# A change to a kernel

A Trainium2 kernel in raw Bass. Each change is traced through the code before it is run; then its result is given, and at the end why.

## The inputs

From the reference program:

~~~python
kernel_name = 'mk_conv_preact_d4_conv_nchw16_02b452'
~~~

The reference program's inputs, by name, type and shape:

~~~text
x: float32 [4, 16, 512, 512]
L0_conv_blk1_w1: float32 [1, 3, 5, 5]
L0_conv_blk1_b1: float32 [1]
L0_conv_blk1_w2: float32 [1, 3, 5, 5]
L0_conv_blk1_b2: float32 [1]
L0_conv_blk1_w3: float32 [1, 3, 5, 5]
L0_conv_blk1_b3: float32 [1]
L0_conv_blk1_a: float32 []
L0_conv_blk1_b: float32 []
L0_conv_blk1_c: float32 []
L0_conv_blk2_w1: float32 [1, 3, 5, 5]
L0_conv_blk2_b1: float32 [1]
L0_conv_blk2_w2: float32 [1, 3, 5, 5]
L0_conv_blk2_b2: float32 [1]
L0_conv_blk2_w3: float32 [1, 3, 5, 5]
L0_conv_blk2_b3: float32 [1]
L0_conv_blk2_a: float32 []
L0_conv_blk2_b: float32 []
L0_conv_blk2_c: float32 []
L1_conv_weight_int8: float32 [16, 16, 3, 3]
L1_conv_scale_weight: float32 [16]
L1_conv_bias: float32 [16]
L3_conv_w_real: float32 [16, 16, 3, 3]
L3_conv_w_imag: float32 [16, 16, 3, 3]
L3_conv_b_real: float32 [16]
L3_conv_b_imag: float32 [16]
~~~

## The kernel

This version passes the check below. Parts that the changes do not touch are left out, as marked.

~~~python
from contextlib import ExitStack
from dataclasses import dataclass
import numpy as np
import concourse.bass as bass
from concourse import mybir
F32 = mybir.dt.float32
F16 = mybir.dt.float16
ALU = mybir.AluOpType
ACT = mybir.ActivationFunctionType
AX = mybir.AxisListType
NB, NC, NH, NW = 4, 16, 512, 512
PAD = 8
PW = NW + 2 * PAD
RW = 2 * PW
CP = 32 * RW
VP = 2 * CP
# ... lines 17 to 25 left out
def constants():
# ... lines 27 to 57 left out
        r, ch = p // 16, p % 16
# ... lines 59 to 107 left out
    for c8 in range(8):
        hcs[:, c8, :, c8:24:8] = np.stack([np.ones((128, 4)), np.cos(th * h), np.sin(th * h)], 2)
        for m in range(3):
            for half in range(2):
                summed[8 * m + c8::32, half, 16 * m + 8 * half + c8] = 1
# ... lines 113 to 123 left out
        self.sem, self.n = sem, 0
# ... lines 125 to 135 left out
class Kernel:
    def __init__(self, nc, top, a, k, out):
        self.nc, self.top, self.a, self.k, self.out = nc, top, a, k, out
        self.x = a["x"]
        self.xs = nc.dram_tensor("xs", (NB, NC // 2 + 1, 16, 2, 32, RW), F16).ap()
        self.ys = nc.dram_tensor("ys", (NB, NC // 2 + 1, 16, 2, 32, RW), F16).ap()
# ... lines 142 to 168 left out
    def sem(self, name):
        return self.top.enter_context(self.nc.semaphore(name))
# ... lines 171 to 173 left out
        self.sem = sem
# ... lines 175 to 202 left out
    v.wait_ge(s_pe, base + 1)
    ch.step(v, v.tensor_scalar(K.mean[:, 0:n], psum[:, 0:n], 1.0 / 128, None, ALU.mult))
    ch.step(v, v.tensor_tensor(d, mv[:, :, 0], K.mean[:, 0:n], ALU.subtract))
    ch.step(v, v.tensor_tensor(d, d, d, ALU.mult))
    marks.append(ch.step(v, v.tensor_tensor(d, d, mv[:, :, 1], ALU.add)))
    v.wait_ge(s_pe, base + 2)
    ch.step(v, v.tensor_scalar(K.f_t[1][:, 0:n], psum[:, 0:n], 1.0 / 128, None, ALU.mult))
    return marks
def spread_p(p, ch_sem, marks, K, mv, psum, n, s_pe):
    p.wait_ge(ch_sem, marks[0])
    p.matmul(psum[:, 0:n], K.ones[:, :], mv[:, :, 0], start=True, stop=True).then_inc(s_pe, 1)
    p.wait_ge(ch_sem, marks[1])
    p.matmul(psum[:, 0:n], K.ones[:, :], K.f_t[0][:, 0:n], start=True, stop=True).then_inc(s_pe, 1)
def own(v, ch, K, dst, tab, tmp):
    mine = K.pt[:, 8:16]
    each = bass.AP(tensor=mine.tensor, offset=mine.offset, ap=[list(mine.ap[0]), [0, NB], [1, 8]])
    tv = tmp[:, 0:32].rearrange("p (b g) -> p b g", g=8)
    ch.step(v, v.tensor_tensor(tv, tab[:, 0:32].rearrange("p (b g) -> p b g", g=8), each, ALU.mult))
    ch.step(v, v.tensor_reduce(dst, tv, AX.X, ALU.add))
def layer0(K):
    nc, a, k, top = K.nc, K.a, K.k, K.top
    sb, ps, sem = K.sb, K.ps, K.sem
    xs, ys, x, x1 = K.xs, K.ys, K.x, K.x1
    f_t, rstd, ones, pt = K.f_t, K.rstd, K.ones, K.pt
    cscale, cbias, wq, swq, gm, vm, sv, blhs = K.cscale, K.cbias, K.wq, K.swq, K.gm, K.vm, K.sv, K.blhs
    NU = NB * 16
    NG = 8 * NB
    with ExitStack() as ctx:
        xin = [sb(ctx, f"a_x{i}", [128, 2, 2048], F32) for i in range(2)]
        h = sb(ctx, "a_hl", [128, 8, 2, PW], F16)
        wc = [sb(ctx, f"wc{i}", [128, 2, 2, 3, 9, 32], F16) for i in range(2)]
        ast = sb(ctx, "a_st", [128, 8, 6], F32)
        am = sb(ctx, "a_mv", [128, 1, 2], F32)
        amm = sb(ctx, "a_mr", [128, 2], F32)
        ap = ps(ctx, "a_p", [128, 512])
        rep = sb(ctx, "rep", [16, 128], F32)
        w16 = sb(ctx, "w16", [16, 3, 144], F32)
        rp = sb(ctx, "rp", [128, 3, 144], F32)
        qf = sb(ctx, "qf", [128, 3, 128], F32)
        ur = sb(ctx, "ur", [128, 6, 16, 3], F32)
        ui = sb(ctx, "ui", [128, 6, 16, 3], F32)
        vf = sb(ctx, "vf", [48, 6, 48], F32)
        c2b = sb(ctx, "c2b", [128, 16], F32)
        tfb = sb(ctx, "tfb", [128, 288], F32)
        tt_ = [sb(ctx, f"c_t{i}", [128, 512], F32) for i in range(3)]
        chs = sb(ctx, "w_chs", [128, 2, 2, 64], F32)
        mw = [sb(ctx, f"w_mw{i}", [128, 2, n], F32) for i, n in enumerate((48, 80))]
        mwh = [sb(ctx, f"w_mwh{i}", [128, 2, n], F16) for i, n in enumerate((48, 80))]
        wt = [sb(ctx, f"w_wt{i}", [128, 1792], F16) for i in range(2)]
        yt = [sb(ctx, f"c_y{i}", [128, 4, 2, PW], F16) for i in range(2)]
        st = sb(ctx, "c_st", [128, 8, 6], F32)
        win = [sb(ctx, "c_w0", [128, 16, RW], F16)]
        with ExitStack() as inner:
            sel = sb(inner, "sel", [96, 3, 32, 128], F16)
            emb = sb(inner, "emb", [15, 3, 96], F32)
            tri = sb(inner, "tri", [96, 3], F32)
            wd = sb(inner, "wd", [15, 2, 3, 5], F32)
            we = sb(inner, "we", [15, 2, 3, 9], F32)
            pv = sb(inner, "pv", [128, 2, 8], F32)
            cc = sb(inner, "cc", [96, 2, 9], F32)
            cp = sb(inner, "cp", [96, 3, 2, 9], F16)
            cch = sb(inner, "cch", [96, 18], F16)
            c2 = sb(inner, "c2", [128, 32], F32)
            s0 = sb(inner, "s0", [128, 2, 2], F32)
            p1 = ps(inner, "p1", [128, 512])
            p3 = ps(inner, "p3", [128, 3, 2, 512])
        win.append(sb(ctx, "c_w1", [128, 16, RW], F16))
        pp = ps(ctx, "c_p", [128, 4, 512])
        pq = ap[:, 16:512]
# ... lines 272 to 279 stand in the diff
        c_pe, c_act, c_hi, c_lo, c_pad, c_bn, c_mm, c_ag = (sem("c_" + n) for n in ("pe", "act", "hi", "lo", "pad", "bn", "mm", "ag"))
        w_c, w_f, w_t, w_sel, w_hi = (sem("w_" + n) for n in ("c", "f", "t", "sel", "hi"))
        w_td = [sem(f"w_td{i}") for i in range(2)]
        ch = Chain(a_v)
        mark = {}
        def place(u):
# ... lines 286 to 294 stand in the diff
        def pair(b, g, slot=0, bk=0):
            return ((b * 9 + g) * 16 * 2 + slot) * CP + bk * RW
        def n_xs(i):
            return 16 * sum(2 + (r % 8 in (0, 7)) for r in range(i))
# ... lines 299 to 305 stand in the diff
            return xin[u % 2][:, 0, :].rearrange("p (g w) -> p g w", w=NW)
        def views(i):
            xr = xin[i % 2][:, :, :].rearrange("p c (r w) -> p c r w", w=NW)
            if i == 1:
                return [(xr[:, c], yt[c][:, :, 0, PAD:PAD + NW], yt[c][:, :, 1, PAD:PAD + NW]) for c in range(2)]
            return [(xr, *(h[:, :, l, PAD:PAD + NW].rearrange("p (c r) w -> p c r w", c=2) for l in range(2)))]
        def halves_of(i):
            return yt if i == 1 else [h[:, 4 * c:4 * c + 4] for c in range(2)]
        def wide(blk, z, var):
            if z is None:
                return p3[:, var, :, 0:288].rearrange("p h (c b d) -> p b d h c", b=2, d=9)[:, blk]
            return wc[0][:, blk, z, var].rearrange("p d (h c) -> p d h c", h=2)
        pads = [(slice(0, PAD), slice(2 * PAD, PAD, -1)), (slice(PAD + NW, PW), slice(PW - PAD - 2, PW - 2 * PAD - 2, -1))]
        d0 = f_t[0][:, 0:1]
        ve, sq, r0, t0 = (z[:, 0:1] for z in f_t[2:6])
        with nc.Block() as block:
            @block.vector
            def _(v):
                def v0(i):
                    v.wait_ge(a_ld[i % 2], 128 * (i // 2 + 1))
                    for j in range(8):
                        v.bn_stats(ast[:, j, :], xin[i % 2][:, j // 4, 512 * (j % 4):512 * (j % 4) + 512]).then_inc(a_bn, 1)
                    v.wait_ge(a_bn, 8 * (i + 1))
                    mark["m", i] = ch.step(v, v.bn_aggr(am[:, 0, :], ast[:, :, :].rearrange("p a b -> p (a b)")))
                def v1(i):
                    v.wait_ge(a_p, 2 * i + 1)
                    ch.step(v, v.tensor_scalar(amm[:, 0:1], ap[:, 0:1], 1.0 / 128, None, ALU.mult))
                    ch.step(v, v.tensor_tensor(d0, am[:, :, 0], amm[:, 0:1], ALU.subtract))
                    mark["d", i] = ch.step(v, v.scalar_tensor_tensor(d0, d0, d0, am[:, :, 1], ALU.mult, ALU.add))
                def v2(i):
                    v.wait_ge(a_p, 2 * i + 2)
                    ch.step(v, v.tensor_scalar(f_t[1][:, 0:1], ap[:, 1:2], 1.0 / 128, None, ALU.mult))
                    mark["rt", i] = root(v, ch, a_rt, i + 1, ve, sq, r0, t0, f_t[1][:, 0:1], rstd[:, 0:1], EPS5)
                    ch.step(v, v.tensor_scalar(amm[:, 1:2], rstd[:, 0:1], GS, None, ALU.mult))
                    xv = xin[i % 2][:, :, :].rearrange("p c n -> p (c n)")
                    v.tensor_scalar(xv, xv, amm[:, 0:1], amm[:, 1:2], ALU.subtract, ALU.mult).then_inc(a_g, 1)
                    v.wait_ge(a_g, i + 1)
                def v3(i):
                    v.wait_ge(a_hi, i + 1)
                    for xr, hi, lo in views(i):
                        t = v.tensor_tensor(lo, xr, hi, ALU.subtract)
                    t.then_inc(a_lo, 1)
                def taps():
                    v.wait_ge(w_ld, 320)
                    for d, runs in enumerate([[(2, 0, 5)], [(1, 0, 2), (4, 2, 1), (6, 3, 2)], [(0, 0, 2), (4, 2, 1), (7, 3, 2)]]):
                        for to, fr, n in runs:
                            mark["we"] = ch.step(v, v.tensor_tensor(
                                we[:, :, d, to:to + n], wd[:, :, d, fr:fr + n], over(pv[0:15, :, d:d + 1], [[8, 2], [0, n]]), ALU.mult))
                def square():
                    v.wait_ge(w_p, 1)
                    ch.step(v, v.tensor_copy(cc[:, :, :].rearrange("p b d -> p (b d)"), p1[0:96, 0:18]))
                    sq_ = c2[0:27, 8:26].rearrange("p (b d) -> p b d", b=2)
                    ch.step(v, v.tensor_tensor(sq_, cc[0:27], cc[0:27], ALU.mult))
                    mark["sum"] = ch.step(v, v.tensor_reduce(c2[0:27, 0:2], sq_, AX.X, ALU.add))
                def pieces():
                    v.wait_ge(w_p, 2)
                    mark["w"] = ch.step(v, v.tensor_scalar(c2[:, 2:4], p1[:, 32:34], 1e-30, None, ALU.max))
                    v.wait_ge(w_rt, 1)
                    ch.step(v, v.reciprocal(c2[:, 6:8], c2[:, 4:6]))
                    ch.step(v, v.tensor_scalar(s0[:, 0, :], c2[:, 6:8], WS, None, ALU.mult))
                    ch.step(v, v.tensor_tensor(cc[:, :, :], cc[:, :, :], over(s0[0:96, 0, :], [[1, 2], [0, 9]]), ALU.mult))
                    for z in range(3):
                        ch.step(v, v.tensor_copy(cp[:, z], cc[:, :, :]))
                        if z < 2:
                            ch.step(v, v.tensor_tensor(cc[:, :, :], cc[:, :, :], cp[:, z], ALU.subtract))
                    c18 = cch[:, :].rearrange("p (b d) -> p b d", b=2)
                    ch.step(v, v.tensor_scalar(c18, cp[:, 0], tri[:, 0:1], None, ALU.mult))
                    for z in (1, 2):
                        mark["cch"] = ch.step(v, v.scalar_tensor_tensor(c18, cp[:, z], tri[:, z:z + 1], c18, ALU.mult, ALU.add))
# ... lines 375 to 450 left out
                    ts(ui[q, 5], rr[q, 0], m0, ALU.mult, -1.0, ALU.mult)
                    for t in range(3):
                        six(ur[q, 3 + t], ui[q, 3 + t], [vf[:, f, 16 * t:16 * t + 16] for f in range(6)])
                    ts(vf[:, :, :], vf[:, :, :], sv[q, 0:1])
                    ch.step(v, v.tensor_copy(vm[:, 0], vf[:, :, :]))
                    tt(vm[:, 1], vf[:, :, :], vm[:, 0], ALU.subtract)
                    ts(blhs[:, :], blhs[:, :], sv[0:2, 0:1], ALU.mult, GS, ALU.mult)
                    ts(sv[:, 1:2], sv[:, 1:2], 1.0 / GS)
                    v.wait_ge(w_c, 16)
                def table(ht, z):
                    w0 = 8 * ht + 4 * z
                    src = [gm[:, t, :].rearrange("p (f a o) -> p f a o", a=2, o=16)[:, :, 0] if z == 0 else
                           gm[:, t, 16:96].rearrange("p (f o) -> p f o", o=16) for t in range(3)]
                    m0, m1 = (mw[z][:, r].rearrange("p (f o) -> p f o", o=16) for r in range(2))
                    v.scalar_tensor_tensor(m0, src[1], chs[:, z, 0, ht:ht + 1], src[0], ALU.mult, ALU.add).then_inc(w_f, 1)
                    v.wait_ge(w_f, w0 + 1)
                    v.scalar_tensor_tensor(m1, src[2], chs[:, z, 1, ht:ht + 1], m0, ALU.mult, ALU.add).then_inc(w_f, 1)
                    v.wait_ge(w_f, w0 + 2)
                    if ht:
                        v.wait_ge(w_t, 6 * (ht - 1) + 2 + 4 * z)
                    v.tensor_copy(mwh[z][:, 0], mw[z][:, 1]).then_inc(w_f, 1)
                    v.wait_ge(w_f, w0 + 3)
                    v.tensor_tensor(mwh[z][:, 1], mw[z][:, 1], mwh[z][:, 0], ALU.subtract).then_inc(w_f, 1)
                def halves(u, g):
                    n = 4 * u + g
                    y, tl = yt[u % 2], tt_[n % 3]
                    hi, lo = y[:, g, 0, PAD:PAD + NW], y[:, g, 1, PAD:PAD + NW]
                    v.wait_ge(c_act, n + 1)
                    if u >= 2 and g == 0:
                        v.wait_ge(c_yd[u % 2], n_ys(u))
                    elif g == 0:
                        v.wait_ge(a_sd, n_xs(2))
                    v.tensor_scalar(hi, tl[:, :], YS, None, ALU.mult).then_inc(c_hi, 1)
                    v.wait_ge(c_hi, n + 1)
                    v.scalar_tensor_tensor(lo, tl[:, :], YS, hi, ALU.mult, ALU.subtract).then_inc(c_lo, 1)
                def total(u, g):
                    blk, b, p, half = place(u)
                    n, xw, tl = 4 * u + g, xwin(u), tt_[(4 * u + g) % 3]
                    v.wait_ge(c_act, n + 1)
                    if g == 0:
                        v.wait_ge(c_xd[u % 2], 32 * ((u - NU) // 2 + 1))
                    v.tensor_tensor(xw[:, g, :], tl[:, :], xw[:, g, :], ALU.add).then_inc(c_lo, 1)
                    v.wait_ge(c_lo, n + 1)
                    if g == 0 and half == 0 and u > NU:
                        v.wait_ge(c_ag, (u - NU) // 2)
                    v.bn_stats(st[:, 4 * half + g, :], xw[:, g, :]).then_inc(c_bn, 1)
                def extremes(u, g):
                    c = 4 * (u - NU) + g
                    v.tensor_reduce(K.x1max[:, c:c + 1], xwin(u)[:, g, :], AX.X, ALU.max).then_inc(c_mm, 1)
                    v.tensor_reduce(K.x1min[:, c:c + 1], xwin(u)[:, g, :], AX.X, ALU.min).then_inc(c_mm, 1)
                def gather(u):
                    blk, b, p, half = place(u)
                    r = u - NU
                    if half == 1:
                        v.wait_ge(c_bn, 4 * (r + 1))
                        v.bn_aggr(K.mv1[:, r // 2, :], st[:, :, :].rearrange("p a b -> p (a b)")).then_inc(c_ag, 1)
                ch.step(v, v.memset(ones[:, :], 1.0))
                ch.step(v, v.memset(we[:, :, :, :], 0.0))
                mark["blhs"] = ch.step(v, v.memset(blhs[:, :], 0.0))
                v0(0), v1(0), v2(0)
                v0(1), v1(1)
                v3(0)
                v2(1)
                taps()
                square()
                v3(1)
                pieces()
                norms()
                v0(2), v1(2)
# ... lines 520 to 526 stand in the diff
                            channel_weights()
                        if (u, g) == (4, 3):
                            scaled_weights()
                        if (u, g) in ((2, 2), (3, 1)):
                            mark["v", u] = ch.n
                        if table_of(u) is not None and g % 2 == 0:
                            table(table_of(u), g // 2)
                        (total if blk else halves)(u, g)
                        if blk:
                            extremes(u, g)
                    if blk:
                        gather(u)
            @block.tensor
            def _(p):
                def p0(i):
                    p.wait_ge(a_v, mark["m", i])
                    p.matmul(ap[:, 0:1], ones[:, :], am[:, :, 0], start=True, stop=True).then_inc(a_p, 1)
                def p1_(i):
                    p.wait_ge(a_v, mark["d", i])
                    p.matmul(ap[:, 1:2], ones[:, :], d0, start=True, stop=True).then_inc(a_p, 1)
                def products(u, g):
# ... lines 548 to 557 stand in the diff
                        p.wait_ge(c_act, n - 3)
                    for di, dx in enumerate(DX):
                        for z, (wl, xl) in enumerate(((0, 0), (0, 1), (1, 0))):
                            for j in range(4):
                                bk = 4 * g + j
                                var = 0 if (half, bk) == (0, 0) else (2 if (half, bk) == (1, 15) else 1)
                                t = p.matmul(
# ... lines 565 to 570 stand in the diff
                p0(1)
                p1_(1)
                p.wait_ge(w_ld, 320)
                p.wait_ge(a_v, mark["we"])
                for d in range(3):
                    t = p.matmul(p1[0:96, 0:18], emb[:, d, :], we[:, :, d, :], start=d == 0, stop=d == 2)
                t.then_inc(w_p, 1)
                p.wait_ge(a_v, mark["sum"])
                p.matmul(p1[:, 32:34], ones[0:27, :], c2[0:27, 0:2], start=True, stop=True).then_inc(w_p, 1)
                p.wait_ge(w_sel, 16)
                p.wait_ge(a_v, mark["cch"])
                for var in range(3):
                    for col in range(32):
                        t = p.matmul(p3[:, var, col // 16, 18 * (col % 16):18 * (col % 16) + 18], sel[:, var, col, :],
                                     cch[:, :], start=True, stop=True)
                t.then_inc(w_p, 1)
                p0(2)
                p1_(2)
# ... lines 589 to 600 stand in the diff
                            p.matmul(pq[:, 0:432], rep[:, :], w16[:, :, :].rearrange("p j n -> p (j n)"), start=True, stop=True).then_inc(w13_p, 1)
                        if (u, g) == (3, 1):
                            p.wait_ge(a_v, mark["g3"])
                            p.wait_ge(a_v, mark["v", 3])
                            p.matmul(pq[:, 0:1], ones[:, :], c2b[:, 0:1], start=True, stop=True).then_inc(w13_p, 1)
            @block.scalar
            def _(s):
                def hi(i):
                    s.wait_ge(a_g, i + 1)
                    if i > 1:
                        s.wait_ge(a_sd, n_xs(i))
                    for xr, hi_, lo_ in views(i):
                        t = s.activation(hi_, xr, ACT.Copy)
                    t.then_inc(a_hi, 1)
                def evict(u, g):
                    blk, b, _, half = place(u)
                    n = 4 * u + g
                    s.wait_ge(c_pe, n + 1)
                    if n >= 3:
                        s.wait_ge(c_lo, n - 2)
                    s.activation(tt_[n % 3][:, :], pp[:, n % 4, :], ACT.Tanh,
                                 bias=cbias[:, blk:blk + 1], scale=cscale[:, blk:blk + 1]).then_inc(c_act, 1)
                for blk in range(2):
                    pre = f"L0_conv_blk{blk + 1}_"
                    for d, nm in enumerate("abc"):
                        s.dma_start(wd[:, blk, d, :], a[f"{pre}w{d + 1}"].rearrange("a k y x -> (a k y) x")).then_inc(w_ld, 16)
                        s.dma_start(pv[:, blk, d:d + 1], dram(a[pre + nm], 0, [[0, 128], [1, 1]])).then_inc(w_ld, 16)
                        s.dma_start(pv[:, blk, 3 + d:4 + d], dram(a[f"{pre}b{d + 1}"], 0, [[0, 128], [1, 1]])).then_inc(w_ld, 16)
                s.dma_start(emb[:, :, :], k["emb"]).then_inc(w_ld, 16)
                s.dma_start(tri[:, :], k["tri"]).then_inc(w_ld, 16)
                s.dma_start(sel[:, :, :, :], k["sel"]).then_inc(w_sel, 16)
                root_step(s, a_v, mark["rt", 0], a_rt, ve, sq)
                hi(0)
                root_step(s, a_v, mark["rt", 1], a_rt, ve, sq)
                hi(1)
                root_step(s, a_v, mark["w"], w_rt, c2[:, 2:4], c2[:, 4:6])
                s.wait_ge(w_p, 3)
                for blk in range(2):
                    for var in range(3):
                        s.activation(wide(blk, 0, var), wide(blk, None, var), ACT.Copy).then_inc(w_hi, 1)
# ... lines 641 to 647 stand in the diff
                            root_step(s, a_v, mark["sv"], w13_rt, c2b[:, 1:2], c2b[:, 2:3])
                        evict(u, g)
                        if st_ == 2:
                            hi(i)
            @block.gpsimd
            def _(q):
                def mirror(i):
                    q.wait_ge(a_lo, i + 1)
                    for t in yt if i == 1 else [h]:
                        hv = t[:, :, :, :].rearrange("p r l w -> p (r l) w")
                        for to, fr in pads:
                            t = q.tensor_copy(hv[:, :, to], hv[:, :, fr])
                    t.then_inc(a_pad, 1)
                def table(ht, z):
                    wx = wt[ht % 2][:, 384 * z:384 * z + 384].rearrange("p (l f r o) -> p l f r o", l=2, f=3, o=16)
                    mt = wt[ht % 2][:, 768:1792].rearrange("p (l f r o) -> p l f r o", l=2, f=4, o=16)
                    q.wait_ge(w_f, 8 * ht + 4 * z + 4)
                    if ht >= 2 and z == 0:
                        q.wait_ge(w_td[ht % 2], 16 * (ht // 2))
                    for l in range(2):
                        row = over(pt[:, 28:32], [[0, 3], [1, 4], [0, 16]])
                        if z == 0:
                            q.tensor_tensor(wx[:, l], over(mwh[0][:, l, :], [[16, 3], [0, 4], [1, 16]]), row, ALU.mult).then_inc(w_t, 1)
                            continue
                        q.tensor_tensor(wx[:, l], over(mwh[1][:, l, :], [[32, 3], [0, 4], [1, 16]]), row, ALU.mult).then_inc(w_t, 1)
                        q.tensor_tensor(mt[:, l], over(mwh[1][:, l, 16:80], [[16, 4], [0, 8], [1, 16]]),
                                        over(pt[:, 32:40], [[0, 4], [1, 8], [0, 16]]), ALU.mult).then_inc(w_t, 1)
                mirror(0)
# ... lines 676 to 682 stand in the diff
                            table(table_of(u), g // 2)
                        if u < NU:
                            hv = yt[u % 2][:, g]
                            q.wait_ge(c_lo, 4 * u + g + 1)
                            for to, fr in pads:
                                q.tensor_copy(hv[:, :, to], hv[:, :, fr]).then_inc(c_pad, 1)
            @block.sync
            def _(e):
                def load_x(i, channels=(0, 1)):
                    b, g = divmod(i, 8)
                    if i >= 2:
                        e.wait_ge(a_lo, i - 1)
                    for c, r in ((c, r) for c in channels for r in range(4)):
                        e.dma_start(xin[i % 2][:, c, NW * r:NW * r + NW],
                                    dram(x, ((b * NC + 2 * g + c) * NH + 16 * r) * NW, [[NW, 16], [64 * NW, 8], [1, NW]])).then_inc(a_ld[i % 2], 16)
                def store_xs(i):
                    b, g = divmod(i, 8)
                    e.wait_ge(a_pad, i + 1)
                    for c, gp, slot in [(0, g, 1), (1, g + 1, 0)] + [(1, 0, 0)] * (g == 0) + [(0, 8, 1)] * (g == 7):
                        e.dma_start(dram(xs, pair(b, gp, slot), [[VP, 16], [4 * RW, 8], [1, 4 * RW]]),
                                    halves_of(i)[c][:, :, :, :].rearrange("p r l w -> p (r l w)")).then_inc(a_sd, 16)
                def load(u, g):
                    blk, b, p, half = place(u)
                    src = ys if blk else xs
                    if u >= 2:
                        e.wait_ge(c_pe, 4 * (u - 2) + g + 1)
                    elif u == 1 and g == 0:
                        e.wait_ge(a_v, mark["wc"])
                    if blk:
                        r = 16 * b + 2 * min(7, p + 1) + 2
                        e.wait_ge(c_yd[0], n_ys(r))
                        e.wait_ge(c_yd[1], n_ys(r + 1))
                    else:
                        e.wait_ge(a_sd, n_xs(8 * b + min(7, p + 1) + 1))
                    for gp in (0, 1) if p == 0 else (p + 1,):
# ... lines 718 to 724 stand in the diff
                        e.wait_ge(c_mm, 8 * (r - 1))
                        e.wait_ge(c_1d[u % 2], 128 * (r // 2))
                    else:
                        e.wait_ge(a_lo, NG - 1 + u % 2)
                    for m in range(2):
                        e.dma_start(xwin(u)[m::2], rows(x, u, m, NW, NH * NW)).then_inc(c_xd[u % 2], 16)
                def store_y(u, g):
                    blk, b, p, half = place(u)
                    e.wait_ge(c_pad, 8 * u + 2 * g + 2)
                    y = yt[u % 2][:, g].rearrange("p l w -> p (l w)")
                    for m, gp, slot in [(0, p, 1), (1, p + 1, 0)] + [(1, 0, 0)] * (p == 0) + [(0, 8, 1)] * (p == 7):
                        e.dma_start(dram(ys, pair(b, gp, slot, 16 * half) + g * 4 * RW, [[RW, 4], [VP, 16], [1, RW]]), y[m::2]).then_inc(c_yd[u % 2], 16)
                def store_x1(u, g):
                    e.wait_ge(c_lo, 4 * u + g + 1)
                    blk, b, p, half = place(u)
                    for m in range(2):
                        e.dma_start(dram(x1[b], (2 * p + m) * 4 * NW + (2 * half + g // 2) * NW + g % 2 * 64 * 4 * NC * NW,
                                         [[4 * NC * NW, 64], [1, NW]]), xwin(u)[m::2, g]).then_inc(c_1d[u % 2], 16)
                def store_table(ht):
                    e.wait_ge(w_t, 6 * (ht + 1))
                    e.dma_start(K.wtab[ht], wt[ht % 2][:, :]).then_inc(w_td[ht % 2], 16)
                load_x(0)
                load_x(1)
                e.dma_start(rep[:, :], k["rep"]).then_inc(w13_ld, 16)
                e.dma_start(pt[:, :], k["pt"]).then_inc(w13_ld, 16)
                e.dma_start(w16[:, 0, :].rearrange("i (o t) -> i o t", o=16), a["L1_conv_weight_int8"].rearrange("o i y x -> i o (y x)")).then_inc(w13_ld, 16)
                for j, nm in ((1, "L3_conv_w_real"), (2, "L3_conv_w_imag")):
                    e.dma_start(w16[:, j, :], a[nm].rearrange("i o y x -> i (o y x)")).then_inc(w13_ld, 16)
                for nm, j in (("L1_conv_scale_weight", 0), ("L1_conv_bias", 1)):
                    e.dma_start(swq[:, j:j + 1], dram(a[nm], 0, [[0, 8], [1, 16], [1, 1]])).then_inc(w13_ld, 16)
                e.dma_start(K.bf[:, :], dram(a["L1_conv_bias"], 0, [[0, 128], [1, 16]])).then_inc(w13_ld, 16)
                e.dma_start(chs[:, :, :, :], k["chs"]).then_inc(w_c, 16)
                e.wait_ge(a_v, mark["blhs"])
                for j, nm in enumerate(("L3_conv_b_real", "L3_conv_b_imag")):
                    e.dma_start(blhs[j:j + 1, 0:16], a[nm].rearrange("(p n) -> p n", p=1)).then_inc(w13_ld, 16)
                store_xs(0)
                load_x(2)
                store_xs(1)
                for u in range(2):
                    for g in range(4):
                        load(u, g)
                load_x(3)
                for q in range(2):
                    e.dma_start(wc[1][q:128:2].rearrange("p a b v d c -> p (a b v d c)"),
# ... lines 769 to 777 stand in the diff
                            load(u + 2, g)
                        if u + 2 < 2 * NU and late and g == 3:
                            for gg in range(4):
                                load(u + 2, gg)
                        if blk:
# ... lines 783 to 792 stand in the diff
                    e.wait_ge(c_1d[q], 128 * (NU // 2))
                    e.wait_ge(w_td[q], 16 * 32)
def layer1(K, F):
    nc, k = K.nc, K.k
    sb, ps, sem = K.sb, K.ps, K.sem
    f_t, rstd, mean, ones, pt = K.f_t, K.rstd, K.mean, K.ones, K.pt
    swq, wq, whq, xin, d_io = K.swq, K.wq, K.whq, F.ring, F.io
    NXD, NQ, NR, AHEAD = len(F.ring), 6, 3, 7
    NI = NB * 16
    NT = 4 * NI
    with ExitStack() as ctx:
        id32 = sb(ctx, "d_id", [128, 128], F32)
        mx = sb(ctx, "d_mx", [128, 2, 32], F32)
        mxt = sb(ctx, "d_mxt", [64, 1], F32)
        mxd = sb(ctx, "d_mxd", [64, 64], F32)
        sm = sb(ctx, "d_sm", [128, 40], F32)
        qm = sb(ctx, "d_qm", [128, 4], F32)
        qr = sb(ctx, "d_qr", [128, 4], F32)
        qb = sb(ctx, "d_qb", [128, 4], F32)
        up = sb(ctx, "d_up", [128, 1], F32)
        down = sb(ctx, "d_down", [128, 1], F32)
        pp = ps(ctx, "d_pp", [128, 8, 512])
        p1, p2 = pp[:, 0, :], pp[:, 1, :]
        tq = [sb(ctx, f"d_t{i}", [128, 4, NW], F32) for i in range(NR)]
        qt = [sb(ctx, f"d_q{i}", [128, 4, NW + 2], F16) for i in range(NQ)]
        hq = [sb(ctx, f"d_h{i}", [128, 2, NW + 2], F16) for i in range(3)]
        sx = sb(ctx, "d_sx", [128, 4, NW], F32)
        sq_ = sb(ctx, "d_sq", [128, 4, NW + 2], F16)
        qs = sb(ctx, "d_qs", [128, 2, 4], F32)
        qv = sb(ctx, "d_qv", [128, 2], F32)
        st = [sb(ctx, f"d_st{i}", [128, 64, 6], F32) for i in range(2)]
        mv = sb(ctx, "d_mv", [128, NB, 2], F32)
        d_hd = [sem(f"d_hd{i}") for i in range(3)]
        d_sl, d_z, d_c, d_m = (sem("d_" + n) for n in ("sl", "z", "c", "m"))
        d_id, d_v, d_p, d_rt, d_n, d_r, d_q, d_h, d_pe, d_x, d_bn, d_ag = (
            sem("d_" + n) for n in ("idl", "v", "p", "rt", "n", "r", "q", "h", "pe", "x", "bn", "ag"))
        ch = Chain(d_v)
        mark = {}
        with nc.Block() as block:
            @block.vector
            def _(v):
                def close(n):
                    i, j = divmod(n, 4)
                    xj = xin[i % NXD][:, j, :]
                    if i < 2:
                        v.wait_ge(d_h, i + 1)
                    else:
                        v.wait_ge(d_pe, n + 1)
                    v.scalar_tensor_tensor(xj, pp[:, 4 * (i % 2) + j, :], sm[:, 3:4], xj, ALU.mult, ALU.add).then_inc(d_x, 1)
                def clip(i):
                    q = qt[i % NQ][:, :, :].rearrange("p a w -> p (a w)")
                    v.wait_ge(d_c, i + 1)
                    v.tensor_scalar(q, q, 127.0, -127.0, ALU.min, ALU.max).then_inc(d_q, 1)
                def measure(n):
                    i, j = divmod(n, 4)
                    b, g = divmod(i, 16)
                    s = st[b % 2]
                    v.wait_ge(d_x, n + 1)
                    if (g, j) == (0, 0) and b >= 2:
                        v.wait_ge(d_ag, b - 1)
                    v.bn_stats(s[:, 4 * g + j, :], xin[i % NXD][:, j, :]).then_inc(d_bn, 1)
                    if (g, j) == (15, 3):
                        v.wait_ge(d_bn, n + 1)
                        v.bn_aggr(mv[:, b, :], s[:, :, :].rearrange("p a b -> p (a b)")).then_inc(d_ag, 1)
                for t_, (tab, op, sg) in enumerate(((K.x1max, ALU.max, 1.0), (K.x1min, ALU.min, -1.0))):
                    tv = tab[:, :].rearrange("p (u h) -> p u h", h=8)
                    ch.step(v, v.tensor_reduce(mx[:, t_, :], tv, AX.X, op))
                    mark["mx"] = ch.step(v, v.tensor_scalar(mx[:, t_, :], mx[:, t_, :], sg, None, ALU.mult))
# ... lines 861 to 960 left out
            def _(s):
                def scale_in(i):
                    b, g = divmod(i, 16)
# ... lines 964 to 1001 left out
            def _(e):
                def item(t, i):
                    b, g = divmod(i, 16)
# ... lines 1005 to 1025 left out
                def halo(i):
                    b, g = divmod(i, 16)
# ... lines 1028 to 1039 left out
                    for z in range(2):
                        for t in range(2):
                            for s_, src in enumerate((above, below)):
                                p0 = 64 * z + 32 * t + 16 * s_
                                e.dma_start(hq[i % 3][p0:p0 + 16].rearrange("p a w -> p (a w)")[:, 0:2 * (NW + 2) - t],
# ... lines 1045 to 1055 left out
                for i in range(NI + 2):
# ... lines 1057 to 1062 left out
                    elif i < NI:
# ... lines 1064 to 1066 left out
def layer2(K, F):
    nc, k = K.nc, K.k
    sb, ps, sem = K.sb, K.ps, K.sem
# ... lines 1070 to 1075 left out
    with ExitStack() as ctx:
# ... lines 1077 to 1093 left out
        ch = Chain(e_v)
        mark = {}
        def cols(j):
            return max(0, 128 * j - 8), min(512, 128 * j + 136)
        with nc.Block() as block:
            @block.vector
            def _(v):
# ... lines 1101 to 1137 left out
                mark["sum"] = spread_v(v, ch, K, mv3, pv[:, 0, :], 64, e_p, 0)
# ... lines 1139 to 1151 left out
            def _(p):
                def first(i):
                    h = hl[i % 3]
                    for wb in range(4):
# ... lines 1156 to 1160 left out
                        elif i:
# ... lines 1162 to 1193 left out
                def fourth(b):
                    p.wait_ge(e_mo, 2 * b + 2)
                    for half in range(2):
                        t = p.matmul(pm[0:48, :], summed[:, half, :], mo[half][:, :], start=half == 0, stop=half == 1)
# ... lines 1198 to 1210 left out
                spread_p(p, e_v, mark["sum"], K, mv3, pv[:, 0, :], 64, e_p)
            @block.scalar
            def _(s):
                def prepare(i):
                    b, c = divmod(i, NC)
# ... lines 1216 to 1276 left out
            def _(e):
                def plane(t, i):
                    b, c = divmod(i, NC)
# ... lines 1280 to 1286 left out
                def store(i):
                    b, c = divmod(i, NC)
# ... lines 1289 to 1301 left out
def layer3(K, F):
    nc, k, out = K.nc, K.k, K.out
    sb, ps, sem = K.sb, K.ps, K.sem
# ... lines 1305 to 1310 left out
    with ExitStack() as ctx:
# ... lines 1312 to 1339 left out
        ch = Chain(f_v)
        mark = {}
# ... lines 1342 to 1345 left out
        def place(i):
            s_, b = divmod(i, NB)
            return hl[s_ % 3][:, :, b], qh[s_ % 3][:, :, b]
# ... lines 1349 to 1351 left out
        def wait_done(e, i):
            if 0 <= i < NB:
                e.wait_ge(f_os, 3 * (i + 1))
            elif i >= NB:
                e.wait_ge(f_o, i - NB + 1)
        with nc.Block() as block:
            @block.vector
            def _(v):
                def low(i):
                    n, h = item(i)[2], place(i)[0]
                    v.wait_ge(f_hi, i + 1)
                    v.tensor_tensor(h[0:n, 1, :, 0:256], par(gt[i % 3][0:n, :]), h[0:n, 0, :, 0:256], ALU.subtract).then_inc(f_lo, 1)
                def q_low(i):
                    n, qq = item(i)[2], place(i)[1]
# ... lines 1366 to 1422 left out
            def _(p):
                def turn(i):
                    n, h = item(i)[2], place(i)[0]
# ... lines 1426 to 1460 left out
                def product(i, bank, fx):
                    n = item(i)[2]
                    h, qq = place(i)
# ... lines 1464 to 1468 left out
                def half(i, f, bank, l, wl, of_q, start, stop):
                    ht = i // NB - 1
                    w, r = (wq[ht % 3], place(i)[1]) if of_q else (wx[ht % 3], place(i)[0])
# ... lines 1472 to 1484 left out
                def round1(i):
# ... lines 1486 to 1491 left out
                    for z, (l, wl) in enumerate(passes):
                        half(i, 0, 0, l, wl, False, False, False)
                        t = half(i, 1, 1, l, wl, True, z == 0, False)
                    t.then_inc(f_r, 1)
                def round2(i):
# ... lines 1497 to 1502 left out
                    for z, (l, wl) in enumerate(passes):
                        half(i, 1, 1, l, wl, False, False, z == 2)
                        t = half(i, 0, 0, l, wl, True, False, z == 2)
                    t.then_inc(f_p01, 1)
                def round3(i):
# ... lines 1508 to 1514 left out
                    for z, (l, wl) in enumerate(passes):
                        if i < NI:
                            x_ = half(i, 2, 2 + i % 2, l, wl, False, z == 0, False)
                            if z == 2:
                                x_.then_inc(f_r, 1)
                        if i > NB:
                            q_ = half(i - 1, 2, 2 + (i - 1) % 2, l, wl, True, False, z == 2)
# ... lines 1522 to 1542 left out
            def _(s):
# ... lines 1544 to 1552 left out
                def high(i):
                    n, h = item(i)[2], place(i)[0]
# ... lines 1555 to 1569 left out
                def hilbert(i):
                    n, qq = item(i)[2], place(i)[1]
# ... lines 1572 to 1716 left out
~~~

## The check

Each version is built for the chip and then run in the instruction-level simulator with its race detector on. The run must end, and the outputs must be finite and agree with the reference within bounds. A version can fail by a data race, a semaphore race, a deadlock, NaN or inf, wrong values, a read of memory that it has not written, or a refusal by the build. The simulator fills memory that was never written with NaN and refuses most reads of bytes that still belong to an earlier tile. The race detector takes semaphore waits and drains, with what follows from them, as order. Queue order serves between TensorE's matmuls and transposes, except in the row-tile case below; on another engine it does not order a compute instruction's write after an earlier compute instruction's read, whatever the distance. It also counts as data races, when nothing orders them, two engines on one PSUM bank and 32-partition quadrant, reads included; two matmuls from different row tiles of one tiling mode into one bank and quadrant; and two Pool instructions in which different Q7 cores both read or both write the same 16 partitions, the cores being counted from each operand's start partition. A wait on an engine's compute instruction covers its earlier compute instructions. Most reads of SBUF or PSUM bytes last written under another tensor's name are refused, padding included.

## Change 1, to the kernel above

~~~diff
--- before.py
+++ after.py
@@ -272,8 +272,7 @@
         w_ld, w_p, w_rt, w13_ld, w13_p, w13_rt, a_v = (sem(n) for n in ("w0_ld", "w0_p", "w0_rt", "w13_ld", "w13_p", "w13_rt", "a_v"))
         a_ld = [sem(f"a_ld{i}") for i in range(2)]
         a_sd, a_bn, a_p, a_rt, a_g, a_hi, a_lo, a_pad, w_sw = (sem("a_" + n) for n in ("sd", "bn", "p", "rt", "g", "hi", "lo", "pad", "sw"))
-        c_ld = [sem(f"c_ld{i}") for i in range(2)]
-        c_l0 = [sem(f"c_l0{i}") for i in range(2)]
+        c_ld = [[sem(f"c_ld{i}{j}") for j in range(4)] for i in range(2)]
         c_yd = [sem(f"c_yd{i}") for i in range(2)]
         c_xd = [sem(f"c_xd{i}") for i in range(2)]
         c_1d = [sem(f"c_1d{i}") for i in range(2)]
@@ -286,9 +285,13 @@
             blk, r = divmod(u, NU)
             b, q = divmod(r, 16)
             return blk, b, q // 2, q % 2
-        def stage_of(u, g):
-            nxt, half = (u + 1) // 2 + 2, u % 2
-            return (nxt, (g + 2) % 4) if nxt < NG and g // 2 == half else (None, None)
+        def first_group(i):
+            image, j = divmod(i - 3, 8)
+            return 64 * image + 4 + 7 * j if i > 2 else -2
+        steps = {first_group(i) + z: (i, z) for i in range(2, NG) for z in range(4)}
+        loads_x = {first_group(i - 2) + 4 + 2 * c: (i, c) for i in range(4, NG) for c in range(2)}
+        def stage_of(n):
+            return steps.get(n, (None, None))
         def rows(t, u, m, row, chan):
             blk, b, p, half = place(u)
             return dram(t, b * NC * NH * NW + (2 * p + m) * chan + 256 * half * row, [[row, 64], [64 * row, 4], [1, NW]])
@@ -299,7 +302,7 @@
         def n_ys(u):
             return 16 * sum(8 + 4 * (place(r)[2] in (0, 7)) for r in range(u % 2, u, 2))
         def n_win(u):
-            return 128 * sum(1 + (place(r)[2] == 0) for r in range(u % 2, u + 1, 2) if r)
+            return 32 * sum(1 + (place(r)[2] == 0) for r in range(u % 2, u + 1, 2))
         def table_of(u):
             return u - 60 if 0 <= u - 60 < 64 else None
         def xwin(u):
@@ -520,7 +523,7 @@
                 for u in range(2 * NU):
                     blk, b, p, half = place(u)
                     for g in range(4):
-                        i, s = stage_of(u, g)
+                        i, s = stage_of(4 * u + g)
                         if i is not None:
                             (v0, v1, v2, v3)[s](i)
                         if (u, g) == (2, 3):
@@ -548,10 +551,7 @@
                     blk, b, pr, half = place(u)
                     n = 4 * u + g
                     pg, buf, wu = pp[:, n % 4, :], win[half], wc[pr % 2]
-                    if u == 0:
-                        p.wait_ge(c_l0[g // 2], 128)
-                    elif g == 0:
-                        p.wait_ge(c_ld[half], n_win(u))
+                    p.wait_ge(c_ld[half][g], n_win(u))
                     if (u, g) == (2, 0):
                         p.wait_ge(w_sw, 32)
                     if n >= 4:
@@ -565,6 +565,12 @@
                                     pg[32 * j:32 * j + 32, :], wu[:, blk, wl, var, di, :],
                                     buf[:, bk, xl * PW + PAD + dx:xl * PW + PAD + dx + NW],
                                     start=(di == 0 and z == 0), stop=(di == 8 and z == 2), tile_position=(0, 32 * j))
+                        if di == 4:
+                            i, s = stage_of(n - 1)
+                            if s == 0:
+                                p0(i)
+                            if s == 1:
+                                p1_(i)
                     t.then_inc(c_pe, 1)
                 p0(0)
                 p1_(0)
@@ -589,12 +595,7 @@
                 p.wait_ge(a_v, mark["wc"])
                 for u in range(2 * NU):
                     for g in range(4):
-                        i, s = stage_of(u, g)
                         products(u, g)
-                        if s == 0:
-                            p0(i)
-                        if s == 1:
-                            p1_(i)
                         if (u, g) == (2, 2):
                             p.wait_ge(w13_ld, 160)
                             p.wait_ge(a_v, mark["v", 2])
@@ -641,7 +642,7 @@
                 s.wait_ge(a_v, mark["wc"])
                 for u in range(2 * NU):
                     for g in range(4):
-                        i, st_ = stage_of(u, g)
+                        i, st_ = stage_of(4 * u + g)
                         if st_ == 2:
                             root_step(s, a_v, mark["rt", i], a_rt, ve, sq)
                         if (u, g) == (4, 3):
@@ -676,7 +677,7 @@
                 mirror(1)
                 for u in range(2 * NU):
                     for g in range(4):
-                        i, s = stage_of(u, g)
+                        i, s = stage_of(4 * u + g)
                         if s == 3:
                             mirror(i)
                         if table_of(u) is not None and g % 2 == 0:
@@ -718,7 +719,7 @@
                         for h8 in range(2):
                             e.dma_start(win[half][gp % 2 + 2 * h8:128:4, 4 * g:4 * g + 4].rearrange("p k w -> p (k w)"),
                                         dram(src, pair(b, gp, 0, 16 * half + 4 * g) + h8 * (8 * VP - RW),
-                                             [[CP, 16], [RW, 2], [1, 4 * RW]])).then_inc(c_ld[half] if u else c_l0[g // 2], 16)
+                                             [[CP, 16], [RW, 2], [1, 4 * RW]])).then_inc(c_ld[half][g], 16)
                 def load_res(u):
                     r = u - NU
                     if r >= 2:
@@ -769,9 +770,10 @@
                                 wc[0][1 - q:128:2].rearrange("p a b v d c -> p (a b v d c)")).then_inc(w_sw, 16)
                 for u in range(2 * NU):
                     blk, b, p, half = place(u)
-                    late = u < NU and half == 0
+                    late = u < NU and u % 16 == 2 or u == 0
                     for g in range(4):
-                        i, s = stage_of(u, g)
+                        n = 4 * u + g
+                        i, s = stage_of(n)
                         if s == 3:
                             store_xs(i)
                         if u + 2 < 2 * NU and not late:
@@ -783,10 +785,12 @@
                             store_x1(u, g)
                         else:
                             store_y(u, g)
-                        if g == 0 and NU <= u + 1 < 2 * NU:
+                        if g == 0 and NU + 2 <= u + 1 < 2 * NU:
                             load_res(u + 1)
-                        if g == 1 and u // 2 + 4 < NG:
-                            load_x(u // 2 + 4, (half,))
+                        if g == 0 and u in (NU - 4, NU - 3):
+                            load_res(u + 4)
+                        if n in loads_x:
+                            load_x(loads_x[n][0], (loads_x[n][1],))
                         if g == 2 and u and table_of(u - 1) is not None:
                             store_table(table_of(u - 1))
                 for q in range(2):
~~~

### Trace

**Step 1: the hunks in order.**
- Semaphores: `c_ld` becomes a 2x4 table and `c_l0` goes.
- Schedule: `stage_of(u, g)` becomes `stage_of(n)` over the dictionary `steps`, and a dictionary `loads_x` is added.
- `n_win` counts in 32s and includes u = 0.
- The vector, scalar and gpsimd loops pass `4 * u + g`.
- `products` waits on `c_ld[half][g]`. At `di == 4` it calls `stage_of(n - 1)` and may issue `p0` or `p1_`, which write `ap` and increment `a_p`. The calls after `products` are gone.
- `load` increments `c_ld[half][g]`.
- The sync loop changes `late`, the `load_res` places and the `load_x` places.

**Step 2: window semaphores.** Does each wait match its increments? A `load(u, g)` issues two DMAs per gp, 32 in all, and 64 when p == 0. `n_win(0)` = 64 and `n_win(2)` = 96. For u = 1 the range is r = 1, p = 0, giving 64; u = 3 gives 96. Can the next load's increments fill the count early? `load(u, g)` first waits `c_pe >= 4*(u-2)+g+1`, whose matmul follows the wait on that same semaphore. At most one generation per semaphore is outstanding, as one semaphore per in-flight slot requires. `n_win` closes.

**Step 3: the step table.** `first_group(2)` = -2, `first_group(3)` = 4, `first_group(4)` = 11, `first_group(10)` = 53, `first_group(11)` = 68, `first_group(31)` = 224. The keys for i = 2 are -2:(2,0), -1:(2,1), 0:(2,2), 1:(2,3). Consecutive spans of four do not overlap, since the stride is 7 within an image and larger across images.

**Step 4: i = 2 on the vector engine.** Before the loop stands `v0(2), v1(2)`. At n = 0 comes `v2(2)`, at n = 1 `v3(2)`. Each stage runs once, because negative n is never asked for here.

**Step 5: i = 2 on the tensor engine.** Before the loop, still present, stand `p0(2)` and `p1_(2)`; the hunk there begins after them and removes only the calls inside the loop. Now take `products(0, 0)`: n = 0, so at `di == 4` it evaluates `stage_of(-1)`. Does the dictionary hold that key? Step 3 gives -1:(2,1), so s == 1 and `p1_(2)` is issued a second time. Its wait, `p.wait_ge(a_v, mark["d", 2])`, was already met by the first call.

**Step 6: the count of `a_p`.** Frames 0, 1 and 2 bring 6 increments before the loop. The second `p1_(2)` brings the 7th, `p0(3)` the 8th and `p1_(3)` the 9th. The vector side still waits `2 * i + 1` and `2 * i + 2`, so `v1(3)` waits for 7 and `v2(3)` for 8.

**Step 7: the extra matmul against `v2(2)`.** `v2(2)` at n = 0 waits `a_p >= 6` and reads `ap[:, 1:2]`. The repeated matmul writes `ap[:, 1:2]` and is increment 7. Does anything put the matmul after the read? Its own wait is for `mark["d", 2]`, set in `v1(2)`, before `v2(2)`; `mark["wc"]` is named before the loops, and its producer is in lines left out, but `products(0, 0)` is reached by it and by `c_ld` alone. Does anything put the read after the matmul? `v2(2)` needs only 6. `halves(0, 0)` follows it and waits on `c_act`, too late to help. The pair is a write and a read of one PSUM bank in the same partitions with no order. The Trainium skill's PSUM page states that two engines on one bank and quadrant at once collide, whatever the address.

**Step 8: `v1(3)`.** At n = 5 the vector engine waits `a_p >= 7`, which the repeat already gave, then reads `ap[:, 0:1]`. The producer `p0(3)` is issued in the middle of `products(1, 1)`, after `mark["m", 3]`, and increments to 8. Nothing orders `v1(3)` after it. The vector read may return frame 2's mean, and it races with the write. Frames 3 to 31 inherit the same shift: `v2(3)` waits for 8, which is `p0(3)`, while `p1_(3)` still has to write `ap[:, 1:2]`. Wrong statistics can follow.

**Step 9: could this be a hang or a semaphore race instead?** An extra increment only releases waits sooner, so no wait starves. All `a_p` increments come from TensorE, whose matmuls complete in program order, so increment 7 is always the same instruction. The class stays data race.

**Step 10: `pq` shares the bank.** `pq = ap[:, 16:512]`. `channel_weights()` runs at (2, 3), n = 11, after `v0(4)` set `mark["m", 4]`. `p0(4)` is issued inside `products(3, 0)`, whose waits reach only `c_act >= 9`. If the function reads `pq` there, that is a second unordered bank pair; its body is left out, so this stays a possibility.

**Step 11: x loads and stores.** `loads_x` gives i = 4 at n = 2 and 4, and i = 5 at n = 8 and 10. `load_x(4)` waits `a_lo >= 3`, from `v3(2)` at vector step n = 1, which depends on no later sync instruction. `load_x(5)` waits for 4, from `v3(3)` at n = 7, before n = 8. No cycle shows.

**Step 12: window loads against `store_xs`.** `load(2, g)` needs `n_xs(3)`; `store_xs(2)` is at n = 1 and the late load at n = 3. `load(4)` needs `store_xs(3)` at n = 7, and is issued at u = 2, g = 3. `load(6)` needs frame 4, stored at n = 14, and is issued from n = 16. `load(16)` needs frame 9, stored at n = 49, and is issued from n = 56. `load(20)` needs frame 11, stored at 71, and is issued at n = 75. These hold.

**Step 13: `load_res`.** `load_res(64)` and `load_res(65)` move to u = 60 and 61, waiting `a_lo` 31 and 32. `v3(31)` is at n = 227, before n = 240. Later units start from u = 65 with `load_res(66)`, so none is doubled.

**Step 14: weighing.** The matmul repeated by `stage_of(-1)` is issued on every run. It is unordered with `v2(2)`'s read, and its surplus increment detaches every later `ap` read from its producer. The race should be reported before any output comparison; wrong values rank behind it. The forecast is a data race on the `ap` bank.

Verdict before the run: it fails with a data race (chance of passing: 4 in 100).

### Result

The version failed with a data race.

~~~text
PsumBankConflict: PSUM bank conflict (core 0): PE WRITE(a_p) and the earlier DVE READ(a_p) both use PSUM bank 0, partitions 0-31, and nothing orders them: the earlier instruction is DVE instruction #94 and engine PE is only synchronized with DVE instructions through #93.
Prior Instruction I-233 : DVE TensorScalarPtr wait:S[a_p]>=6 out=[dt.float32@f_t1_set:[[64, 128], [1, 1]]] in=[dt.float32@a_p_set+1:[[512, 128], [1, 1]], 0.0078125] op0=AluOpType.mult reverse0=False op1=AluOpType.bypass reverse1=False apply_transpose=False is_tensor_scalar_addr=False is_scalar_tensor_tensor=False is_tensor_tensor_scan=False negate_second_output=False  update:S[a_v]++1
Current Instruction I-5643 :  PE Matmult wait:S[a_v]>=64 out=[dt.float32@a_p_set+1:[[512, 128], [1, 1]]] in=[dt.float32@f_t0_set:[[64, 128], [1, 1]], dt.float32@ones_set:[[128, 128], [1, 128]]] start_tensor_calc=True stop_tensor_calc=True tile_size=(128, 128) tile_position=(0, 0)  update:S[a_p]++1
~~~

## Trying a fix

Steps 5 to 7 found it: I-5643 is the second `p1_(2)`, waiting `a_v` 64 (DVE #93); I-233 (DVE #94) is the `v2(2)` read after `a_p` 6. One copy must go. Step 10's likely `pq` reads at (2, 3) and (4, 3) need marks covering them.

~~~diff
--- before.py
+++ after.py
@@ -529,6 +529,8 @@
                         if (u, g) == (2, 3):
                             channel_weights()
+                            mark["m", i] = ch.n
                         if (u, g) == (4, 3):
                             scaled_weights()
+                            mark["d", i] = ch.n
                         if (u, g) in ((2, 2), (3, 1)):
                             mark["v", u] = ch.n
@@ -592,5 +594,4 @@
                 t.then_inc(w_p, 1)
                 p0(2)
-                p1_(2)
                 p.wait_ge(a_v, mark["wc"])
                 for u in range(2 * NU):
~~~

`p1_(2)` now comes once, inside `products(0, 0)`, so `v2(2)` waits for it and every later `a_p` count fits again. `p0(4)` waits until `channel_weights()` is done, and `p1_(5)` until `scaled_weights()` is; neither function should need a later matmul, so no cycle shows. The risk is in their left-out bodies: reuse of `am` or `d0` between stages, or a read outside the chain. A pass is likely. Chance of passing: 80 in 100.

The patched version passed the check.

The pass confirms that the program runs clean with one `p1_(2)` (not run on a chip). The patch cures the fault: a matmul and its surplus increment are gone, and the new schedule stays. The two re-marked waits rest on a guess at left-out bodies, and no run tested them alone. With them `p0(4)` and `p1_(5)` wait, in mid-product, for the chained steps of those functions. Step 10 spoke only of (2, 3); the read at (4, 3) is a guess of the try itself.

## Why change 1 failed

The deciding rule is on the PSUM page of the Trainium skill: two engines on one bank and quadrant need an order, whatever the columns. Before the change, `stage_of(0, 0)` began frame 2 at stage 2, so the loop never reissued its matmuls. A chip could be harmed too: besides a possible collision, later `a_p` waits pass one increment early and `v1(3)` can read an old mean (not run).

The trace in hindsight. The verdict before the run was right. Step 5 decided it by evaluating `stage_of(-1)`, and step 7 named the very pair in the message.

Step 3 is false in a detail: "the stride is 7 within an image and larger across images" misses frame 2 to frame 3, which is -2 to 4, a stride of 6. The spans still do not overlap.

The message settles the doubt in step 7 about `mark["wc"]`: it does not order the matmul after the read. The early release in step 8 follows from the code but was not seen in a run.

Step 10 rested on a left-out body. Its hazard is likely, since `v0(4)` now comes before `channel_weights()` on the vector engine. The patched version guards against it, but no run shows whether it was real.

To carry over. When a schedule becomes a lookup table that one engine reads with a shifted index, list the entries below the loop's first trip and check that the shift cannot reach a stage already issued before the loop. Recount the semaphore that this stage increments.
